# A change to a kernel

A Trainium2 kernel in raw Bass. Each change is traced through the code before it is run; then its result is given, and at the end why.

## The inputs

The reference program's inputs, by name, type and shape:

~~~text
x: float32 [3125, 256]
src: int32 [53125]
dst: int32 [53125]
edge_weight: float32 [53125]
L0_gnn_W0: float32 [128, 256]
L0_gnn_b0: float32 [128]
L0_gnn_W1: float32 [128, 128]
L0_gnn_b1: float32 [128]
L0_mix_wq: float32 [256, 256]
L0_mix_wk: float32 [256, 256]
L0_mix_wv: float32 [256, 256]
L0_mix_wo: float32 [256, 256]
L0_mix_bo: float32 [256]
L0_mix_ln_k_g: float32 [64]
L0_mix_ln_k_b: float32 [64]
L0_mix_ln_v_g: float32 [64]
L0_mix_ln_v_b: float32 [64]
L0_ffn_gate_w: float32 [256, 8]
L0_ffn_gate_b: float32 [8]
L0_ffn_w1: float32 [8, 256, 1024]
L0_ffn_b1: float32 [8, 1024]
L0_ffn_w2: float32 [8, 1024, 256]
L0_ffn_b2: float32 [8, 256]
~~~

## The kernel

This version passes the check below. Parts that the changes do not touch are left out, as marked.

~~~python
from contextlib import ExitStack, contextmanager
import concourse.bass as bass
from concourse import mybir
from concourse.alu_op_type import AluOpType as ALU
F32 = mybir.dt.float32
BF16 = mybir.dt.bfloat16
F16 = mybir.dt.float16
I32 = mybir.dt.int32
ACT = mybir.ActivationFunctionType
AX_X = mybir.AxisListType.X
ds = bass.ds
N = 3125
E = 53125
D = 256
H = 128
P = 128
NT = 25
NE = 8
# ... lines 19 to 23 left out
FMAX = 3.4028234663852886e38
LAST = N - (NT - 1) * P
NP = NT * P
# ... lines 27 to 29 left out
EP = 125
ET = E // EP
B5 = 5
# ... lines 33 to 39 stand in the diff
SLOTS = 5
def ge(eng, semaphore, value):
    if not isinstance(value, int) or value > 0:
        eng.wait_ge(semaphore, value)
def tiles(eng, step):
    for j in range(SLOTS):
        step(j, j)
    with eng.Fori(1, NT // SLOTS) as i:
        for s in range(SLOTS):
            step(i * SLOTS + s, s)
def tiles_ahead(eng, ahead, step):
    ahead(0, 0)
    for j in range(SLOTS):
        ahead(j + 1, (j + 1) % SLOTS)
        step(j, j)
    with eng.Fori(1, NT // SLOTS - 1) as i:
        for s in range(SLOTS):
            ahead(i * SLOTS + s + 1, (s + 1) % SLOTS)
            step(i * SLOTS + s, s)
    for s in range(SLOTS):
        j = NT - SLOTS + s
# ... lines 61 to 66 stand in the diff
        def sb(name, shape, dt=F32):
            return ctx.enter_context(nc.sbuf_tensor(name, shape, dt))
        def sem(name):
            return ctx.enter_context(nc.semaphore(name))
# ... lines 71 to 73 left out
        adj_dram = dram("adj_dram", [NT, P, NP])
        xbuf_dram = dram("xbuf_dram", [NE * XS, D])
        ybuf_dram = dram("ybuf_dram", [NE * XS, D])
        X1 = sb("X1", [P, NT, D])
        XN = sb("XN", [P, NT, D])
        HT = sb("HT", [P, 2, NP])
        ADJ = sb("ADJ", [P, SLOTS, NP])
        P01 = sb("P01", [P, NT, D])
        Y = sb("Y", [P, NT, H])
        stage = sb("stage", [P, SLOTS, D])
# ... lines 84 to 95 left out
        adjf = ADJ[:, :, :].rearrange("p s n -> p (s n)")
# ... lines 97 to 102 left out
        ones_f = sb("ones_f", [P, P])
        ident = sb("ident", [P, P])
        before_f = sb("before_f", [P, P])
        before = sb("before", [P, P], BF16)
# ... lines 107 to 113 left out
        work = sb("work", [P, SLOTS, D])
# ... lines 115 to 129 left out
        wkvT = htf[:, 2944:3968].rearrange("p (c n) -> p c n", c=2)
        wq_n = p01[:, 5104:5616].rearrange("p (r n) -> p r n", r=2)
        woT = p01[:, 5616:6128].rearrange("p (r n) -> p r n", r=2)
        W0T = sb("W0T", [P, 2, H])
        W1T = sb("W1T", [P, H])
        b1T = sb("b1T", [P, F // P, NE])
        gate_w = sb("gate_w", [P, 2, NE])
        rows = sb("rows", [1, 2 * D + NE + 2 * D])
        bo_r = rows[:, 0:D]
        gb1_r = rows[:, D:D + H]
        gate_b = rows[:, D + H:D + H + NE]
# ... lines 141 to 153 left out
        M = sb("M", [P, 2, D])
        nmx = sb("nmx", [P, SLOTS])
        rsum = sb("rsum", [P, SLOTS])
        rrec = sb("rrec", [P, SLOTS])
# ... lines 158 to 160 left out
        tb8 = M[:, 0, 0:NT * NE].rearrange("p (t e) -> p t e", e=NE)
        tc8 = M[:, 1, 0:NT * NE].rearrange("p (t e) -> p t e", e=NE)
        rt = yf[:, 2 * NT * NE:3 * NT * NE].rearrange("p (a t) -> p a t", t=NT)
        sidx = sb("sidx", [P, NT], I32)
        gidx = sb("gidx", [P, NT], I32)
        kp = sb("kp", [P, NT])
        w1s = adjf[:, 0:4096].rearrange("p (s c f) -> p s c f", s=2, c=2)
# ... lines 168 to 180 stand in the diff
        lnr = sb("lnr", [P, NT])
        lna = sb("lna", [P, NT])
        lnb = sb("lnb", [P, NT])
        ps = ctx.enter_context(nc.psum_tensor("ps", [P, 8, 512], F32))
# ... lines 185 to 203 left out
        s_ald = [sem(f"s_ald{i}") for i in range(SLOTS)]
        s_stage = sem("s_stage")
        s_xn = sem("s_xn")
# ... lines 207 to 211 left out
        s_acc = sem("s_acc")
        s_w = sem("s_w")
        s_wt = sem("s_wt")
# ... lines 215 to 222 stand in the diff
        s_hvar = sem("s_hvar")
        s_hroot = sem("s_hroot")
        s_khat = sem("s_khat")
        s_kvt = sem("s_kvt")
        s_kvp = sem("s_kvp")
        s_t1 = sem("s_t1")
# ... lines 229 to 243 stand in the diff
        s_one8 = sem("s_one8")
        s_cnt = sem("s_cnt")
        s_slot = sem("s_slot")
        s_disp = sem("s_disp")
        s_b2 = sem("s_b2")
        s_wl = [sem(f"s_wl{i}") for i in range(2)]
        s_xbt = sem("s_xbt")
        s_xbv = sem("s_xbv")
        s_hid = sem("s_hid")
        s_hidv = sem("s_hidv")
# ... lines 254 to 261 stand in the diff
        m_carry = sem("m_carry")
        m_own = sem("m_own")
# ... lines 264 to 270 left out
        m_store = sem("m_store")
        m_pair = sem("m_pair")
# ... lines 273 to 280 stand in the diff
            count = eng.value_load(rounds[0:1, 0:1], min_val=1, max_val=E // CAP + 1)
            with eng.If(count > 1):
                with eng.Fori(1, count) as k:
# ... lines 284 to 286 left out
        def _(sp):
# ... lines 288 to 291 left out
            half = lambda name: a[name].rearrange("(r p) n -> p r n", p=P)
# ... lines 293 to 304 left out
            sp.dma_start(X1[:, 0:NT - 1, :], a["x"][0:(NT - 1) * P, :].rearrange("(j p) d -> p j d", p=P)).then_inc(s_x, 16)
            sp.wait_ge(s_const, 6)
            sp.dma_start(X1[0:LAST, NT - 1, :], a["x"][(NT - 1) * P:N, :]).then_inc(s_x, 16)
# ... lines 308 to 312 left out
            def store(j, slot):
                sp.wait_ge(s_bev, 7 * (j + 1))
                sp.dma_start(adj_dram[ds(j, 1), :, :].rearrange("a p n -> p (a n)"), ADJ[:, slot, :]).then_inc(s_ast[slot], 16)
# ... lines 316 to 322 left out
            with more_rounds(sp) as k:
# ... lines 324 to 327 left out
                with sp.Fori(0, NT) as j:
                    tile = k * NT + j - NT
                    sp.dma_start(ADJ[:, 0, :], adj_dram[ds(j, 1), :, :].rearrange("a p n -> p (a n)")).then_inc(m_load, 16)
                    sp.wait_ge(m_add, tile * NR + NR)
                    sp.dma_start(adj_dram[ds(j, 1), :, :].rearrange("a p n -> p (a n)"), ADJ[:, 0, :]).then_inc(m_store, 16)
                    sp.wait_ge(m_store, tile * 16 + 16)
                    sp.sem_inc(m_carry, 1)
            for half in range(2):
# ... lines 336 to 343 stand in the diff
                    for j in range(SLOTS):
                        load(i * SLOTS + j, j, False)
            for l in (0, 1):
                def load(j, slot):
                    if l == 0:
                        if isinstance(j, int):
# ... lines 350 to 352 left out
                    else:
                        if isinstance(j, int):
# ... lines 355 to 364 stand in the diff
            def tokens(e, s):
                sp.dma_start(xbs[:, s, :, :], xbuf_dram[ds(e * XS, XS), :].rearrange("(c p) f -> p c f", p=P)).then_inc(s_wl[s], 16)
            def ystore(e, s):
                sp.wait_ge(s_yv, 4 * (e + 1))
                sp.dma_start(ybuf_dram[ds(e * XS, XS), :].rearrange("(c p) f -> p c f", p=P), ybs[:, s, :, :]).then_inc(s_yst[s], 16)
# ... lines 370 to 379 left out
            for s in range(2):
                ystore(NE - 2 + s, s)
# ... lines 382 to 388 stand in the diff
            gp.memset(zeros, 0.0).then_inc(s_zero, 1)
            gp.memset(adjf[0:EP, 0:1600], 0.0).then_inc(s_zero, 1)
            gp.memset(dummy[:, :], 0.0).then_inc(s_zero, 1)
            gp.iota(iota_i, pattern=[[1, 640]], base=0, channel_multiplier=0).then_inc(s_const, 1)
            gp.memset(ones_f[:, :], 1.0).then_inc(s_const, 1)
# ... lines 394 to 400 left out
            gp.memset(X1[:, NT - 1, :], 0.0).then_inc(s_const, 1)
            gp.wait_ge(s_recz, 16)
            gp.wait_ge(s_zero, 3)
            def scatter(b, q):
# ... lines 405 to 409 left out
                for i in range(B5):
                    gp.indirect_dma_start(rec_dram[:, :], bass.IndirectOffsetOnAxis(ap=idx5[:, q, i:i + 1], axis=0),
                                          rec5[:, q, i, :], None, bounds_check=CAP * NG - 1, oob_is_err=False).then_inc(s_scat[q], 16)
            scatter(0, 0)
# ... lines 414 to 431 stand in the diff
            with more_rounds(gp) as k:
                gp.wait_ge(m_idx, k)
# ... lines 434 to 437 left out
                with gp.Fori(0, NB) as b:
# ... lines 439 to 443 left out
                    for i in range(B5):
                        gp.indirect_dma_start(rec_dram[:, :], bass.IndirectOffsetOnAxis(ap=idx5[:, 0, i:i + 1], axis=0),
                                              rec5[:, 0, i, :], None, bounds_check=CAP * NG - 1, oob_is_err=False).then_inc(m_scat, 16)
                    gp.wait_ge(m_scat, b * (16 * B5) + 16 * B5)
                    gp.wait_ge(m_own, batch + 1)
# ... lines 449 to 461 stand in the diff
                n = P if j < NT - 1 else LAST
                gp.indirect_dma_start(xbuf_dram[:, :], bass.IndirectOffsetOnAxis(ap=sidx[0:n, j:j + 1], axis=0),
                                      XN[0:n, j, :], None, bounds_check=NE * XS - 1, oob_is_err=False).then_inc(s_disp, 16)
            for s in range(2):
                gp.wait_ge(s_yst[s], 16 * NE // 2)
# ... lines 467 to 473 stand in the diff
            def batch(b, q, first):
                if not first:
                    act.wait_ge(s_scat[q], 16 * B5 * ((b - q) // 2) if isinstance(b, int) else first_wait(b, q))
# ... lines 477 to 486 left out
            def kv(j, s):
                act.wait_ge(phase["mixa", "prod"], j + 1)
# ... lines 489 to 491 left out
                nc.scalar.activation(sq[:, s, :], bank, ACT.Square).then_inc(s_sq, 1)
# ... lines 493 to 497 left out
            def evac(j, slot, first):
                for q in range(7):
                    w = 4 if q < 6 else 1
                    if q == 0 and not first:
                        act.wait_ge(s_ast[slot], j * 8 if slot == 0 else (j - 1) * 8)
# ... lines 503 to 511 left out
            act.wait_ge(s_xn, NT)
            for half in range(2):
                def st(j, slot, first):
                    if not (first and half == 0):
                        act.wait_ge(s_tile, half * NT + j - SLOTS + 1)
                    nc.scalar.copy(stage[:, slot, :], XN[:, ds(j, 1), :].rearrange("p a d -> p (a d)")).then_inc(s_stage, 1)
                for j in range(SLOTS):
                    st(j, j, True)
                with act.Fori(1, NT // SLOTS) as i:
                    for j in range(SLOTS):
                        st(i * SLOTS + j, j, False)
# ... lines 523 to 530 stand in the diff
                        if isinstance(j, int):
                            act.wait_ge(phase["hn", "turned"], NT)
                            act.wait_ge(phase["hn", "read"], NT)
                        else:
                            act.wait_ge(s_zt[0], j - SLOTS + 1)
                        nc.scalar.copy(stage[:, s, 0:H], Y[:, ds(j, 1), :].rearrange("p a d -> p (a d)")).then_inc(s_stage, 1)
                    else:
                        if isinstance(j, int):
                            act.wait_ge(phase["sm0", "turned"], NT)
                            act.wait_ge(s_sm[0], NT)
# ... lines 541 to 550 stand in the diff
                        nc.scalar.activation(HT[:, 0, c:c + CHUNK], ps[:, q, 0:CHUNK], ACT.Identity, bias=cols[:, 0:1]).then_inc(s_z[l], 1)
                    else:
# ... lines 553 to 584 stand in the diff
            chain = [0]
            def link(ins):
                chain[0] += 1
                ins.then_inc(s_dve, 1)
                dve.wait_ge(s_dve, chain[0])
# ... lines 590 to 625 left out
            v.tensor_copy(ones_b[:, :], ones_f[:, :]).then_inc(s_constv, 1)
            dve.wait_ge(s_zero, 3)
            def onehot(t, slot):
                v.tensor_scalar(oh[:, slot, 0:NG], iota_g[0:EP, 0:NG], key[:, ds(t, 1)], None, ALU.is_equal).then_inc(s_oh, 1)
            def rank(t, i, par, q):
                dve.wait_ge(s_rank, t + 1)
                v.tensor_tensor_reduce(out=junk[:, i % 5, 0:NG], in0=ps[0:EP, 2 * par:2 * par + 2, :].rearrange("p b n -> p (b n)")[:, 0:NG],
                                       in1=oh[:, i % 5, 0:NG], scale=1.0, scalar=0.0, op0=ALU.mult, op1=ALU.add,
                                       accum_out=pos5[:, q, i % 5:i % 5 + 1]).then_inc(s_rankrd, 1)
# ... lines 635 to 662 left out
            v.tensor_reduce(pmax[:, :], pos_all, AX_X, ALU.max).then_inc(s_max, 1)
# ... lines 664 to 670 left out
            with dve.Fori(0, NT) as j:
                v.bn_stats(bst[:, ds(j, 1), :].rearrange("p a d -> p (a d)"), X1[:, ds(j, 1), :].rearrange("p a d -> p (a d)")).then_inc(s_stats, 1)
            dve.wait_ge(s_stats, NT)
            norm_scale(0)
            with dve.Fori(0, NT) as j:
                v.tensor_scalar(XN[:, ds(j, 1), :].rearrange("p a d -> p (a d)"), X1[:, ds(j, 1), :].rearrange("p a d -> p (a d)"),
                                lnm[:, ds(j, 1)], lnr[:, ds(j, 1)], ALU.subtract, ALU.mult).then_inc(s_xn, 1)
# ... lines 678 to 694 left out
            v.memset(zpad[:, :], 0.0).then_inc(s_wtv, 1)
            def turn(tag):
                def step(j, s):
                    dve.wait_ge(phase[tag, "turned"], j + 1)
                    ge(dve, phase[tag, "prod"], j - SLOTS + 1)
                    v.tensor_copy(work[:, s, :], ps[:, s, 0:D]).then_inc(phase[tag, "xt"], 1)
                return step
            def hsum(j, s):
                dve.wait_ge(s_sq, j + 1)
                v.tensor_reduce(hvar[:, ds(j * NH, NH)], sq[:, s, :].rearrange("p (h d) -> p h d", d=HD), AX_X, ALU.add).then_inc(s_hred, 1)
            tiles_ahead(dve, turn("mixa"), hsum)
# ... lines 706 to 714 left out
            def normed(j, s):
                ge(dve, s_kvt, j - SLOTS + 1)
                v.tensor_tensor(khat[:, s, :].rearrange("p (h d) -> p h d", d=HD),
                                KC[:, ds(j, 1), :].rearrange("p a (h d) -> p (a h) d", d=HD),
                                hrs[:, ds(j * NH, NH)].unsqueeze(2).to_broadcast([P, NH, HD]), ALU.mult).then_inc(s_khat, 1)
# ... lines 720 to 744 left out
            v.tensor_copy(work[:, 1, :], ps[:, 1, 0:D]).then_inc(s_t1v, 1)
            dve.wait_ge(s_m, 1)
            v.tensor_copy(M[:, 0, :], ps[:, 2, 0:D])
            v.tensor_copy(M[:, 1, :], ps[:, 3, 0:D]).then_inc(s_mv, 1)
            def mixed(j, s):
                dve.wait_ge(phase["mixb", "prod"], j + 1)
                xj = X1[:, ds(j, 1), :].rearrange("p a d -> p (a d)")
                v.tensor_tensor(xj, xj, ps[:, 5 + s % 3, 0:D], ALU.add).then_inc(phase["mixb", "read"], 1)
            tiles_ahead(dve, turn("mixb"), mixed)
            dve.wait_ge(s_recl, 16)
            def pair(j, jr, first):
                if not (first and jr < 5):
                    dve.wait_ge(s_bmm, j * NR + (jr - 4))
                f = jr % 5
# ... lines 759 to 766 left out
            with more_rounds(dve) as k:
                v.tensor_scalar(pos_all, pos_all, -float(CAP), None, ALU.add).then_inc(m_dve, 1)
                dve.wait_ge(m_dve, k * 3 - 2)
                v.tensor_scalar(big_all, pos_all, 0.0, 1.0e8, ALU.is_lt, ALU.mult).then_inc(m_dve, 1)
# ... lines 771 to 775 left out
                with dve.Fori(0, NT) as j:
# ... lines 777 to 779 left out
                    with dve.Fori(0, NR) as r:
# ... lines 781 to 785 left out
                        part = ADJ[:, 0, :].rearrange("p (r g) -> p r g", g=NR)[:, :, ds(r, 1)].rearrange("p r a -> p (r a)")
                        v.tensor_tensor(part, part, ps[:, 7, 0:P], ALU.add).then_inc(m_add, 1)
# ... lines 788 to 823 stand in the diff
                v.tensor_scalar(XN[:, ds(j, 1), :].rearrange("p a d -> p (a d)"), X1[:, ds(j, 1), :].rearrange("p a d -> p (a d)"),
                                lnm[:, ds(j, 1)], lnr[:, ds(j, 1)], ALU.subtract, ALU.mult).then_inc(s_xn2, 1)
            def logit(j, s):
                dve.wait_ge(phase["gate", "prod"], j + 1)
                v.tensor_copy(LG[:, ds(j, 1), :].rearrange("p a d -> p (a d)"), ps[:, 5 + s % 3, 0:NE]).then_inc(phase["gate", "read"], 1)
            tiles_ahead(dve, turn("gate"), logit)
            dve.wait_ge(phase["gate", "read"], NT)
# ... lines 831 to 861 left out
            link(v.memset(big[:, :], 10000.0))
            link(v.memset(nbig[:, :], -10000.0))
            v.engine_nop().then_inc(s_slot, 1)
            def yblock(e, s):
                for c in range(4):
                    n = min(P, CAPX - c * P)
# ... lines 868 to 894 stand in the diff
            def ranks(t, i, par, first):
                acc = ps[0:EP, 2 * par:2 * par + 2, :].rearrange("p b n -> p (b n)")
# ... lines 897 to 900 left out
                for n, (lhs, s) in enumerate(((notbefore, (i - 2) % 5), (ones_b, (i - 1) % 5), (before, i % 5))):
                    for c0, c1 in ((0, 512), (512, NG)):
                        last = nc.tensor.matmul(acc[:, c0:c1], lhs[0:EP, 0:EP], oh[:, s, c0:c1],
                                                start=bool(start and n == 0), stop=True, skip_group_check=True)
                last.then_inc(s_rank, 1)
# ... lines 906 to 919 left out
            nc.tensor.transpose(ps[0:1, 7, 0:EP], pmax[:, :], ident[0:EP, 0:EP]).then_inc(s_max, 1)
            pe.wait_ge(s_w, 16 * NWL)
            def flip(dst, src, n=P):
                return nc.tensor.transpose(dst, src, ident[0:n, 0:n])
            for w, name in enumerate((wk_n, wv_n)):
                for r in range(2):
                    for c in range(2):
                        flip(ps[:, c, w * D + r * P:w * D + (r + 1) * P], name[:, r, c * P:(c + 1) * P]).then_inc(s_wt, 1)
            for r in range(2):
                for c in range(2):
                    flip(ps[:, 2, c * D + r * P:c * D + (r + 1) * P], wo_n[:, r, c * P:(c + 1) * P]).then_inc(s_wt, 1)
            for c in range(2):
                flip(ps[:, 3, c * P:(c + 1) * P], W0_n[:, c * P:(c + 1) * P]).then_inc(s_wt, 1)
            flip(ps[:, 3, 2 * P:3 * P], W1_n).then_inc(s_wt, 1)
# ... lines 934 to 945 stand in the diff
                    pe.wait_ge(phase[tag, "xt"], j + 1)
                    ge(pe, read, j - 1)
                    o = ps[:, 5 + s % 3, 0:width]
                    nc.tensor.matmul(o, work[:, s, 0:P], weight[:, 0, :], start=True, stop=False)
                    last = nc.tensor.matmul(o, work[:, s, P:2 * P], weight[:, 1, :], start=False, stop=bias is None)
                    if bias is not None:
                        last = nc.tensor.matmul(o, ones_f[0:1, :], bias, start=False, stop=True)
# ... lines 953 to 959 stand in the diff
                for c in range(2):
                    kh = khat[:, s, c * P:(c + 1) * P]
                    nc.tensor.matmul(ps[:, 4 + c, 0:P], kh, khat[:, s, D + c * P:D + (c + 1) * P], start=first, stop=True, skip_group_check=True)
                    nc.tensor.matmul(ps[:, 2 + c, 0:1], kh, ones_f[:, 0:1], start=first, stop=True, skip_group_check=True)
                nc.tensor.matmul(ps[:, 6, 0:D], ones_f[:, :], khat[:, s, D:2 * D], start=first, stop=True, skip_group_check=True).then_inc(s_kvt, 1)
            tiles(pe, kvprod)
            pe.wait_ge(s_kvp, 1)
            for c in range(2):
                last = nc.tensor.matmul(ps[:, c, 0:D], kvp[:, c, :], wq_n[:, c, :], start=True, stop=True)
            last.then_inc(s_t1, 1)
            pe.wait_ge(s_t1v, 1)
            for i in range(2):
                for c in range(2):
# ... lines 973 to 979 stand in the diff
                blocks(j, False)
            pe.wait_ge(s_bev, 7 * NT)
            with more_rounds(pe) as k:
                with pe.Fori(0, NG) as g:
# ... lines 984 to 987 left out
            def spmm1(half):
                def tile(j, slot, loaded, first):
                    pe.wait_ge(s_ald[slot], loaded)
                    pe.wait_ge(s_stage, half * NT + j + 1)
                    for dd in range(2):
                        for q in range(4):
                            last = nc.tensor.matmul(ps[:, dd * 4 + q, 0:CHUNK], stage[:, slot, dd * H:(dd + 1) * H],
                                                    ADJ[:, slot, q * CHUNK:(q + 1) * CHUNK], start=first, stop=True, skip_group_check=True)
                    last.then_inc(s_tile, 1)
                if half == 0:
                    pe.wait_ge(s_bev, 7 * NT)
                else:
                    pe.wait_ge(s_acc, 8)
                r = NT // SLOTS
                for j in range(SLOTS):
                    tile(j, j, (half * r + 1) * 16, j == 0)
                with pe.Fori(1, r) as i:
                    for j in range(SLOTS):
# ... lines 1006 to 1019 stand in the diff
                    k = (2 + l) * (NT // SLOTS)
                    pe.wait_ge(s_ald[s], (k + 1) * 16 if isinstance(j, int) else (ztile.i + k + 1) * 16)
                    pe.wait_ge(s_stage, (2 + l) * NT + j + 1)
                    first = isinstance(j, int) and j == 0
                    for q in range(8):
                        last = nc.tensor.matmul(ps[:, q, 0:CHUNK], stage[:, s, 0:H], ADJ[:, s, q * CHUNK:(q + 1) * CHUNK],
                                                start=first, stop=True, skip_group_check=True)
                    last.then_inc(s_zt[l], 1)
                for j in range(SLOTS):
                    ztile(j, j)
                with pe.Fori(1, NT // SLOTS) as i:
# ... lines 1031 to 1061 stand in the diff
                    for c in range(2):
# ... lines 1063 to 1081 stand in the diff
def kernel(**inputs):
    import numpy as np
# ... lines 1084 to 1095 left out
~~~

## The check

Each version is built for the chip and then run in the instruction-level simulator with its race detector on. The run must end, and the outputs must be finite and agree with the reference within bounds. A version can fail by a data race, a semaphore race, a deadlock, NaN or inf, wrong values, a read of memory that it has not written, or a refusal by the build. The simulator fills memory that was never written with NaN and refuses most reads of bytes that still belong to an earlier tile.

## Change 1, to the kernel above

~~~diff
--- before.py
+++ after.py
@@ -33,7 +33,7 @@
 NB = ET // B5
 OHW = NG
 MAGIC = float(1.5 * 2 ** 23)
-CHUNK = 400
+CHUNK = 391
 EPS = 1e-5
 NWL = 18
 NTR = 24
@@ -61,6 +61,12 @@
         if j + 1 < NT:
             ahead(j + 1, (s + 1) % SLOTS)
         step(j, s)
+def straight_ahead(ahead, step):
+    ahead(0, 0)
+    for j in range(NT):
+        if j + 1 < NT:
+            ahead(j + 1, (j + 1) % SLOTS)
+        step(j, j % SLOTS)
 def graph_program(nc, a, out):
     ctx = ExitStack()
     with ctx:
@@ -168,13 +174,16 @@
         w2s = adjf[:, 4096:8192].rearrange("p (s c f) -> p s c f", s=2, c=8)
         xbs = adjf[:, 8192:10240].rearrange("p (s c f) -> p s c f", s=2, c=4)
         xbT = adjf[:, 10240:12288].rearrange("p (s c f) -> p s c f", s=2, c=2)
-        b2_r = adjf[0:1, 12288:12288 + NE * D]
+        b2_b = adjf[:, 12288:12288 + NE * D]
         hmT = htf[:, 0:4096].rearrange("p (c f) -> p c f", c=8)
         ybs = htf[:, 4096:6144].rearrange("p (s c f) -> p s c f", s=2, c=4)
         G = P01
         big = sb("big", [P, 1])
         nbig = sb("nbig", [P, 1])
         zpad = sb("zpad", [P, 1])
+        sums = sb("sums", [P, NT])
+        check = sb("check", [P, 1])
+        odd = sb("odd", [1, 1], I32)
         nanm = work[:, 0:2, :].bitcast(I32)
         bst = sb("bst", [P, NT, 6])
         lnm = sb("lnm", [P, NT])
@@ -215,8 +224,9 @@
         s_wtv = sem("s_wtv")
         s_xz = sem("s_xz")
         phase = {}
-        for tag in ("mixa", "mixb", "hn", "sm0", "sm1", "gate"):
-            for what in ("staged", "turned", "xt", "prod", "read"):
+        for tag, steps in (("mixa", "turned xt prod"), ("mixb", "turned xt prod read"), ("gate", "turned xt prod read"),
+                           ("hn", "turned read"), ("sm0", "turned"), ("sm1", "turned")):
+            for what in steps.split():
                 phase[tag, what] = sem(f"{tag}_{what}")
         s_sq = sem("s_sq")
         s_hred = sem("s_hred")
@@ -229,15 +239,15 @@
         s_t1v = sem("s_t1v")
         s_m = sem("s_m")
         s_mv = sem("s_mv")
-        s_bo = sem("s_bo")
         s_z = {l: sem(f"s_z{l}") for l in (0, 1)}
         s_zt = {l: sem(f"s_zt{l}") for l in (0, 1)}
         s_nm = {l: sem(f"s_nm{l}") for l in (0, 1)}
         s_ex = {l: sem(f"s_ex{l}") for l in (0, 1)}
         s_rr = {l: sem(f"s_rr{l}") for l in (0, 1)}
         s_sm = {l: sem(f"s_sm{l}") for l in (0, 1)}
-        s_sum = sem("s_sum")
-        s_tanh = sem("s_tanh")
+        s_sum = [sem(f"s_sum{l}") for l in (0, 1)]
+        s_tanh = [sem(f"s_tanh{l}") for l in (0, 1)]
+        s_x1h = sem("s_x1h")
         s_x1 = sem("s_x1")
         s_xn2 = sem("s_xn2")
         s_exp8 = sem("s_exp8")
@@ -254,8 +264,7 @@
         s_y = sem("s_y")
         s_yv = sem("s_yv")
         s_yst = [sem(f"s_yst{i}") for i in range(2)]
-        s_gat = sem("s_gat")
-        s_yk = sem("s_yk")
+        s_gat = [sem(f"s_gat{j}") for j in range(NT)]
         s_max = sem("s_max")
         s_rounds = sem("s_rounds")
         m_dve = sem("m_dve")
@@ -273,8 +282,10 @@
         m_mm = sem("m_mm")
         m_add = sem("m_add")
         s_fin = sem("s_fin")
-        s_cdve = sem("s_cdve")
-        s_dbg = sem("s_dbg")
+        s_check = sem("s_check")
+        s_odd = sem("s_odd")
+        s_fixed = sem("s_fixed")
+        s_again = sem("s_again")
         s_out = sem("s_out")
         @contextmanager
         def more_rounds(eng):
@@ -336,8 +347,8 @@
                 def load(j, slot, first):
                     if not (first and half == 0):
                         sp.wait_ge(s_tile, half * NT + j - SLOTS + 1)
-                    sp.dma_start(ADJ[:, slot, 0:NP // 2],
-                                 adj_dram[ds(j, 1), :, half * (NP // 2):(half + 1) * (NP // 2)].rearrange("a p n -> p (a n)")).then_inc(s_ald[slot], 16)
+                    sp.dma_start(ADJ[:, slot, 0:4 * CHUNK],
+                                 adj_dram[ds(j, 1), :, half * 4 * CHUNK:(half + 1) * 4 * CHUNK].rearrange("a p n -> p (a n)")).then_inc(s_ald[slot], 16)
                 for j in range(SLOTS):
                     load(j, j, True)
                 with sp.Fori(1, NT // SLOTS) as i:
@@ -355,10 +366,10 @@
                             sp.wait_ge(s_zt[0], NT - SLOTS + 1 + j)
                         else:
                             sp.wait_ge(s_zt[1], j - SLOTS + 1)
-                    sp.dma_start(ADJ[:, slot, :], adj_dram[ds(j, 1), :, :].rearrange("a p n -> p (a n)")).then_inc(s_ald[slot], 16)
+                    sp.dma_start(ADJ[:, slot, 0:8 * CHUNK], adj_dram[ds(j, 1), :, 0:8 * CHUNK].rearrange("a p n -> p (a n)")).then_inc(s_ald[slot], 16)
                 tiles(sp, load)
             sp.wait_ge(s_zt[1], NT)
-            sp.dma_start(b2_r, a["L0_ffn_b2"].rearrange("(a e) d -> a (e d)", a=1)).then_inc(s_b2, 16)
+            sp.dma_start(b2_b, a["L0_ffn_b2"].rearrange("e d -> (e d)").partition_broadcast(P)).then_inc(s_b2, 16)
             def weights(e, s):
                 sp.dma_start(w1s[:, s, :, :], a["L0_ffn_w1"][ds(e, 1), :, :].rearrange("a (c p) f -> p (a c) f", p=P)).then_inc(s_wl[s], 16)
                 sp.dma_start(w2s[:, s, :, :], a["L0_ffn_w2"][ds(e, 1), :, :].rearrange("a (c p) f -> p (a c) f", p=P)).then_inc(s_wl[s], 16)
@@ -382,7 +393,14 @@
             for j in range(NT):
                 sp.wait_ge(s_fin, j + 1)
                 n = P if j < NT - 1 else LAST
-                sp.dma_start(out[j * P:j * P + n, :], X1[0:n, j, :]).then_inc(s_out, 16)
+                sp.dma_start(out[j * P:j * P + n, :], XN[0:n, j, :]).then_inc(s_out, 16)
+            sp.wait_ge(s_odd, 1)
+            with sp.If(sp.value_load(odd[0:1, 0:1], min_val=0, max_val=1) > 0):
+                for j in range(NT):
+                    n = P if j < NT - 1 else LAST
+                    sp.wait_ge(s_fixed, j + 1)
+                    sp.dma_start(out[j * P:j * P + n, :], XN[0:n, j, :]).then_inc(s_again, 16)
+                sp.wait_ge(s_again, 16 * NT)
             sp.wait_ge(s_out, 16 * NT)
         @block.gpsimd
         def _(gp):
@@ -414,18 +432,6 @@
             with gp.Fori(0, NB // 2) as m:
                 scatter(m * 2 + 1, 1)
                 scatter(m * 2 + 2, 0)
-            def staging(tag, source, ready):
-                def step(j, s):
-                    ready(j)
-                    ge(gp, phase[tag, "turned"], j - SLOTS + 1)
-                    gp.tensor_copy(*source(j, s)).then_inc(phase[tag, "staged"], 1)
-                return step
-            def flat(t):
-                return t.rearrange("p a d -> p (a d)")
-            gp.wait_ge(s_xn, NT)
-            tiles(gp, staging("mixa", lambda j, s: (stage[:, s, :], flat(XN[:, ds(j, 1), :])), lambda j: None))
-            gp.wait_ge(phase["mixa", "turned"], NT)
-            tiles(gp, staging("mixb", lambda j, s: (stage[:, s, :], flat(XN[:, ds(j, 1), :])), lambda j: None))
             gp.wait_ge(s_ast[0], 16 * (NT // 2 + 1))
             gp.wait_ge(s_ast[1], 16 * (NT // 2))
             gp.wait_ge(s_rounds, 1)
@@ -449,13 +455,6 @@
                 gp.wait_ge(m_recl, k * 16)
                 gp.sem_inc(m_carry, 1)
                 gp.inc_swdge_sem([m_scat], [16 * ET], mode="sub")
-            gp.wait_ge(s_acc, 16)
-            tiles(gp, staging("hn", lambda j, s: (stage[:, s, :].rearrange("p (c n) -> p c n", c=2), HT[:, :, ds(j * P, P)]), lambda j: None))
-            for l in (0, 1):
-                gp.wait_ge(s_z[l], 8)
-                tiles(gp, staging(f"sm{l}", lambda j, s: (stage[:, s, 0:P], HT[:, 0, ds(j * P, P)]), lambda j: None))
-            gp.wait_ge(s_xn2, NT)
-            tiles(gp, staging("gate", lambda j, s: (stage[:, s, :], flat(XN[:, ds(j, 1), :])), lambda j: None))
             gp.wait_ge(s_slot, 1)
             gp.wait_ge(s_xz, 64)
             for j in range(NT):
@@ -467,7 +466,7 @@
             for j in range(NT):
                 n = P if j < NT - 1 else LAST
                 gp.indirect_dma_start(G[0:n, j, :], None, ybuf_dram[:, :],
-                                      bass.IndirectOffsetOnAxis(ap=gidx[0:n, j:j + 1], axis=0)).then_inc(s_gat, 16)
+                                      bass.IndirectOffsetOnAxis(ap=gidx[0:n, j:j + 1], axis=0)).then_inc(s_gat[j], 16)
         @block.scalar
         def _(act):
             act.wait_ge(s_prep, 1)
@@ -523,8 +522,17 @@
                 act.wait_ge(s_tile, (half + 1) * NT)
                 for dd in range(2):
                     for q in range(4):
-                        c = half * 1600 + q * CHUNK
+                        c = (half * 4 + q) * CHUNK
                         nc.scalar.copy(HT[:, dd, c:c + CHUNK], ps[:, dd * 4 + q, 0:CHUNK]).then_inc(s_acc, 1)
+            def tanh(l):
+                def step(j, s):
+                    act.wait_ge(s_sum[l], j + 1)
+                    t = P01[:, ds(j, 1), l * H:(l + 1) * H].rearrange("p a d -> p (a d)")
+                    nc.scalar.activation(t, t, ACT.Tanh).then_inc(s_tanh[l], 1)
+                return step
+            def tanh0(j, s):
+                act.wait_ge(s_sum[0], j + 1)
+                nc.scalar.activation(work[:, s, 0:H], work[:, s, 0:H], ACT.Tanh).then_inc(s_tanh[0], 1)
             for l in (0, 1):
                 def st(j, s):
                     if l == 0:
@@ -541,10 +549,14 @@
                         else:
                             act.wait_ge(s_zt[1], j - SLOTS + 1)
                         nc.scalar.copy(stage[:, s, 0:H], P01[:, ds(j, 1), 0:H].rearrange("p a d -> p (a d)")).then_inc(s_stage, 1)
-                tiles(act, st)
+                for j in range(SLOTS):
+                    st(j, j)
+                if l == 1:
+                    tiles(act, tanh0)
+                with act.Fori(1, NT // SLOTS) as i:
+                    for j in range(SLOTS):
+                        st(i * SLOTS + j, j)
                 act.wait_ge(s_zt[l], NT)
-                if l == 1:
-                    act.wait_ge(phase["sm0", "staged"], NT)
                 for q in range(8):
                     c = q * CHUNK
                     if l == 0:
@@ -553,32 +565,36 @@
                         nc.scalar.copy(HT[:, 0, c:c + CHUNK], ps[:, q, 0:CHUNK]).then_inc(s_z[l], 1)
                 def ex(j, s):
                     act.wait_ge(s_nm[l], j + 1)
-                    ge(act, s_sm[l], j - SLOTS + 1)
-                    nc.scalar.activation(work[:, s, 0:H], ps[:, 5 + s % 3, 0:H], ACT.Exp, bias=nmx[:, s:s + 1],
+                    ge(act, s_sm[0] if l == 0 else s_sum[1], j - SLOTS + 1)
+                    nc.scalar.activation(work[:, s, 0:H], ps[:, s % 3, 0:H], ACT.Exp, bias=nmx[:, s:s + 1],
                                          accum_out=rsum[:, s:s + 1]).then_inc(s_ex[l], 1)
-                tiles(act, ex)
-            def tanh(j, s):
-                act.wait_ge(s_sum, j + 1)
-                nc.scalar.activation(work[:, s, :], work[:, s, :], ACT.Tanh).then_inc(s_tanh, 1)
-            tiles(act, tanh)
+                if l == 0:
+                    tiles(act, ex)
+                else:
+                    tiles_ahead(act, ex, tanh(1))
             act.wait_ge(s_var, 2)
             nc.scalar.activation(lnr[:, :], lnb[:, :], ACT.Sqrt).then_inc(s_root, 1)
             act.wait_ge(s_exp8, 1)
             nc.scalar.activation(ta8, tb8, ACT.Exp).then_inc(s_exp8, 1)
-            def expert(e, s):
+            def rows_out(e, s):
                 for c in range(2):
                     act.wait_ge(s_xbt, 2 * e + c + 1)
                     nc.scalar.copy(xbT[:, s, c, :], ps[:, c, :]).then_inc(s_xbv, 1)
+            def hidden(e):
                 for f in range(8):
                     act.wait_ge(s_hid, 8 * e + f + 1)
                     if f == 0:
                         ge(act, s_y, 4 * e)
                     nc.scalar.activation(hmT[:, f, 0:CAPX], ps[:, 2 + f % 3, 0:CAPX], ACT.Relu, bias=b1T[:, f, ds(e, 1)]).then_inc(s_hidv, 1)
-            expert(0, 0)
-            expert(1, 1)
+            rows_out(0, 0)
+            hidden(0)
+            rows_out(1, 1)
             with act.Fori(1, NE // 2) as i:
-                expert(i * 2, 0)
-                expert(i * 2 + 1, 1)
+                hidden(i * 2 - 1)
+                rows_out(i * 2, 0)
+                hidden(i * 2)
+                rows_out(i * 2 + 1, 1)
+            hidden(NE - 1)
         @block.vector
         def _(dve):
             v = nc.vector
@@ -788,36 +804,49 @@
                         dve.wait_ge(m_add, block_n + 1)
             def hrow(j, s):
                 dve.wait_ge(phase["hn", "turned"], j + 1)
-                v.tensor_copy(XN[:, ds(j, 1), :].rearrange("p a d -> p (a d)"), ps[:, s, 0:D]).then_inc(phase["hn", "xt"], 1)
-                v.tensor_copy(Y[:, ds(j, 1), :].rearrange("p a d -> p (a d)"), ps[:, s, D:D + H]).then_inc(phase["hn", "read"], 1)
-            tiles(dve, hrow)
+                v.tensor_copy(XN[:, j, :], ps[:, s, 0:D])
+                v.tensor_copy(Y[:, j, :], ps[:, s, D:D + H]).then_inc(phase["hn", "read"], 1)
+            for j in range(NT):
+                hrow(j, j % 7)
             for l in (0, 1):
                 def mx(j, s):
                     dve.wait_ge(phase[f"sm{l}", "turned"], j + 1)
                     ge(dve, s_ex[l], j - SLOTS + 1)
-                    v.tensor_reduce(nmx[:, s:s + 1], ps[:, 5 + s % 3, 0:H], AX_X, ALU.max, negate=True).then_inc(s_nm[l], 1)
+                    v.tensor_reduce(nmx[:, s:s + 1], ps[:, s % 3, 0:H], AX_X, ALU.max, negate=True).then_inc(s_nm[l], 1)
                 def scaled(j, s):
                     dve.wait_ge(s_ex[l], j + 1)
                     v.reciprocal(rrec[:, s:s + 1], rsum[:, s:s + 1]).then_inc(s_rr[l], 1)
                     dve.wait_ge(s_rr[l], j + 1)
-                    v.tensor_scalar(P01[:, ds(j, 1), l * H:(l + 1) * H].rearrange("p a d -> p (a d)"), work[:, s, 0:H],
-                                    rrec[:, s:s + 1], None, ALU.mult).then_inc(s_sm[l], 1)
+                    o = P01[:, ds(j, 1), l * H:(l + 1) * H].rearrange("p a d -> p (a d)")
+                    if l == 0:
+                        v.tensor_scalar(o, work[:, s, 0:H], rrec[:, s:s + 1], None, ALU.mult).then_inc(s_sm[0], 1)
+                    else:
+                        v.scalar_tensor_tensor(out=o, in0=work[:, s, 0:H], scalar=rrec[:, s:s + 1],
+                                               in1=XN[:, ds(j, 1), H:2 * H].rearrange("p a d -> p (a d)"),
+                                               op0=ALU.mult, op1=ALU.add).then_inc(s_sum[1], 1)
                 tiles_ahead(dve, mx, scaled)
-            def summed(j, s):
-                if isinstance(j, int) and j < SLOTS:
-                    dve.wait_ge(s_sm[1], NT)
-                else:
-                    dve.wait_ge(s_x1, j - SLOTS + 1)
-                v.tensor_tensor(work[:, s, :], P01[:, ds(j, 1), :].rearrange("p a d -> p (a d)"),
-                                XN[:, ds(j, 1), :].rearrange("p a d -> p (a d)"), ALU.add).then_inc(s_sum, 1)
+                if l == 0:
+                    def summed(j, s):
+                        if isinstance(j, int) and j < SLOTS:
+                            dve.wait_ge(s_sm[0], NT)
+                        else:
+                            dve.wait_ge(s_x1h, j - SLOTS + 1)
+                        v.tensor_tensor(work[:, s, 0:H], P01[:, ds(j, 1), 0:H].rearrange("p a d -> p (a d)"),
+                                        XN[:, ds(j, 1), 0:H].rearrange("p a d -> p (a d)"), ALU.add).then_inc(s_sum[0], 1)
+                    def added0(j, s):
+                        dve.wait_ge(s_tanh[0], j + 1)
+                        xj = X1[:, ds(j, 1), 0:H].rearrange("p a d -> p (a d)")
+                        v.tensor_tensor(xj, xj, work[:, s, 0:H], ALU.add).then_inc(s_x1h, 1)
+                    tiles_ahead(dve, summed, added0)
             def added(j, s):
-                dve.wait_ge(s_tanh, j + 1)
-                xj = X1[:, ds(j, 1), :].rearrange("p a d -> p (a d)")
-                v.tensor_tensor(xj, xj, work[:, s, :], ALU.add).then_inc(s_x1, 1)
-            tiles_ahead(dve, summed, added)
-            dve.wait_ge(s_x1, NT)
-            with dve.Fori(0, NT) as j:
+                dve.wait_ge(s_tanh[1], j + 1)
+                xj = X1[:, ds(j, 1), H:2 * H].rearrange("p a d -> p (a d)")
+                v.tensor_tensor(xj, xj, P01[:, ds(j, 1), H:2 * H].rearrange("p a d -> p (a d)"), ALU.add).then_inc(s_x1, 1)
+            def stats(j, s):
+                dve.wait_ge(s_x1, j + 1)
                 v.bn_stats(bst[:, ds(j, 1), :].rearrange("p a d -> p (a d)"), X1[:, ds(j, 1), :].rearrange("p a d -> p (a d)")).then_inc(s_stats, 1)
+            dve.wait_ge(s_x1h, NT)
+            tiles_ahead(dve, added, stats)
             dve.wait_ge(s_stats, 2 * NT)
             norm_scale(1)
             with dve.Fori(0, NT) as j:
@@ -868,27 +897,40 @@
                     dve.wait_ge(s_y, 4 * e + c + 1)
                     if c == 0:
                         ge(dve, s_yst[s], 16 * ((e - s) // 2) if isinstance(e, int) else yblock.turns)
-                    v.tensor_copy(ybs[0:n, s, c, :], ps[0:n, 5 + c % 2, 0:D]).then_inc(s_yv, 1)
+                    v.tensor_tensor(ybs[0:n, s, c, :], ps[0:n, 5 + c % 2, 0:D], b2_b[0:n, ds(e * D, D)], ALU.add).then_inc(s_yv, 1)
             link(v.memset(ybs, 0.0))
+            link(v.memset(sums[:, :], 0.0))
+            dve.wait_ge(s_b2, 16)
             yblock(0, 0)
             yblock(1, 1)
             with dve.Fori(1, NE // 2) as i:
                 yblock.turns = i * 16
                 yblock(i * 2, 0)
                 yblock(i * 2 + 1, 1)
-            c0 = chain[0]
-            dve.wait_ge(s_gat, 16 * NT)
             for j in range(NT):
                 n = P if j < NT - 1 else LAST
-                g = G[0:n, j, :]
-                link(v.tensor_scalar(g, g, kp[0:n, j:j + 1], None, ALU.mult))
-                v.tensor_scalar(nanm[0:n, 0, :], g, FMAX, None, ALU.is_gt)
-                link(v.tensor_scalar(nanm[0:n, 1, :], g, -FMAX, None, ALU.is_lt))
-                link(v.copy_predicated(g, nanm[0:n, 0, :], big[0:n, :].to_broadcast([n, D])))
-                link(v.copy_predicated(g, nanm[0:n, 1, :], nbig[0:n, :].to_broadcast([n, D])))
-                link(v.tensor_tensor(nanm[0:n, 0, :], g, g, ALU.not_equal))
-                link(v.copy_predicated(g, nanm[0:n, 0, :], zpad[0:n, :].to_broadcast([n, D])))
-                v.tensor_tensor(X1[0:n, j, :], X1[0:n, j, :], g, ALU.add).then_inc(s_fin, 1)
+                dve.wait_ge(s_gat[j], 16)
+                v.scalar_tensor_tensor(out=XN[0:n, j, :], in0=G[0:n, j, :], scalar=kp[0:n, j:j + 1], in1=X1[0:n, j, :],
+                                       op0=ALU.mult, op1=ALU.add, accum_out=sums[0:n, j:j + 1]).then_inc(s_fin, 1)
+            dve.wait_ge(s_fin, NT)
+            link(v.tensor_scalar(sums[:, :], sums[:, :], 0.0, None, ALU.mult))
+            v.tensor_reduce(check[:, :], sums[:, :], AX_X, ALU.add).then_inc(s_check, 1)
+            dve.wait_ge(s_check, 2)
+            v.tensor_scalar(odd[:, :], ps[0:1, 0, 0:1], 0.0, None, ALU.not_equal).then_inc(s_odd, 1)
+            dve.wait_ge(s_odd, 1)
+            with dve.If(dve.value_load(odd[0:1, 0:1], min_val=0, max_val=1) > 0):
+                dve.wait_ge(s_out, 16 * NT)
+                for j in range(NT):
+                    n = P if j < NT - 1 else LAST
+                    g = G[0:n, j, :]
+                    link(v.tensor_scalar(g, g, kp[0:n, j:j + 1], None, ALU.mult))
+                    link(v.tensor_scalar(nanm[0:n, 0, :], g, FMAX, None, ALU.is_gt))
+                    link(v.tensor_scalar(nanm[0:n, 1, :], g, -FMAX, None, ALU.is_lt))
+                    link(v.copy_predicated(g, nanm[0:n, 0, :], big[0:n, :].to_broadcast([n, D])))
+                    link(v.copy_predicated(g, nanm[0:n, 1, :], nbig[0:n, :].to_broadcast([n, D])))
+                    link(v.tensor_tensor(nanm[0:n, 0, :], g, g, ALU.not_equal))
+                    link(v.copy_predicated(g, nanm[0:n, 0, :], zpad[0:n, :].to_broadcast([n, D])))
+                    v.tensor_tensor(XN[0:n, j, :], X1[0:n, j, :], g, ALU.add).then_inc(s_fixed, 1)
         @block.tensor
         def _(pe):
             pe.wait_ge(s_constv, 1)
@@ -934,12 +976,12 @@
             for f in range(8):
                 flip(ps[:, 4, f * NE:(f + 1) * NE], b1_n[:, f * P:(f + 1) * P], NE).then_inc(s_wt, 1)
             nc.tensor.matmul(ps[:, 4, 64:64 + 2 * HD], ones_f[0:1, :], rows[:, 2 * D + NE:2 * D + NE + 2 * HD], start=True, stop=True).then_inc(s_wt, 1)
-            def turns(tag):
+            def turns(tag, ready):
                 def step(j, s):
-                    pe.wait_ge(phase[tag, "staged"], j + 1)
+                    pe.wait_ge(ready, j + 1)
                     ge(pe, phase[tag, "xt"], j - SLOTS + 1)
-                    flip(ps[:, s, 0:P], stage[:, s, 0:P])
-                    flip(ps[:, s, P:2 * P], stage[:, s, P:2 * P]).then_inc(phase[tag, "turned"], 1)
+                    flip(ps[:, s, 0:P], XN[:, j, 0:P])
+                    flip(ps[:, s, P:2 * P], XN[:, j, P:2 * P]).then_inc(phase[tag, "turned"], 1)
                 return step
             def product(tag, weight, width, bias, read):
                 def step(j, s):
@@ -953,7 +995,7 @@
                     last.then_inc(phase[tag, "prod"], 1)
                 return step
             pe.wait_ge(s_wtv, 1)
-            tiles_ahead(pe, turns("mixa"), product("mixa", wkvT, 2 * D, None, s_sq))
+            straight_ahead(turns("mixa", s_xn), product("mixa", wkvT, 2 * D, None, s_sq))
             def kvprod(j, s):
                 pe.wait_ge(s_khat, j + 1)
                 first = isinstance(j, int) and j == 0
@@ -973,7 +1015,7 @@
                     last = nc.tensor.matmul(ps[:, 2 + i, 0:D], work[:, c, i * P:(i + 1) * P], woT[:, c, :], start=(c == 0), stop=(c == 1))
             last.then_inc(s_m, 1)
             pe.wait_ge(s_mv, 1)
-            tiles_ahead(pe, turns("mixb"), product("mixb", M, D, bo_r, phase["mixb", "read"]))
+            straight_ahead(turns("mixb", s_xn), product("mixb", M, D, bo_r, phase["mixb", "read"]))
             pe.wait_ge(phase["mixb", "read"], NT)
             blocks(0, True)
             with pe.Fori(1, NT) as j:
@@ -1006,14 +1048,15 @@
                         tile(i * SLOTS + j, j, (i + half * r + 1) * 16, False)
             spmm1(0)
             spmm1(1)
-            def hrows(j, s):
-                pe.wait_ge(phase["hn", "staged"], j + 1)
-                ge(pe, phase["hn", "read"], j - SLOTS + 1)
-                flip(ps[:, s, 0:P], stage[:, s, 0:P])
-                flip(ps[:, s, P:2 * P], stage[:, s, P:2 * P])
-                nc.tensor.matmul(ps[:, s, D:D + H], stage[:, s, 0:P], W0T[:, 0, :], start=True, stop=False, skip_group_check=True)
-                nc.tensor.matmul(ps[:, s, D:D + H], stage[:, s, P:2 * P], W0T[:, 1, :], start=False, stop=True, skip_group_check=True).then_inc(phase["hn", "turned"], 1)
-            tiles(pe, hrows)
+            pe.wait_ge(s_acc, 16)
+            for j in range(NT):
+                b = j % 7
+                ge(pe, phase["hn", "read"], j - 6)
+                t = [HT[:, c, j * P:(j + 1) * P] for c in range(2)]
+                flip(ps[:, b, 0:P], t[0])
+                flip(ps[:, b, P:2 * P], t[1])
+                nc.tensor.matmul(ps[:, b, D:D + H], t[0], W0T[:, 0, :], start=True, stop=False, skip_group_check=True)
+                nc.tensor.matmul(ps[:, b, D:D + H], t[1], W0T[:, 1, :], start=False, stop=True, skip_group_check=True).then_inc(phase["hn", "turned"], 1)
             pe.wait_ge(phase["hn", "read"], NT)
             for l in (0, 1):
                 def ztile(j, s):
@@ -1031,31 +1074,31 @@
                     ztile.i = i
                     for s in range(SLOTS):
                         ztile(i * SLOTS + s, s)
-                pe.wait_ge(s_z[l], 8)
-                def logits(j, s):
-                    pe.wait_ge(phase[f"sm{l}", "staged"], j + 1)
+                for j in range(NT):
+                    pe.wait_ge(s_z[l], min(max(3, (j * P + P - 1) // CHUNK + 1), 8))
                     ge(pe, s_ex[l], j - 1)
-                    o = ps[:, 5 + s % 3, 0:H]
+                    o = ps[:, j % SLOTS % 3, 0:H]
+                    t = HT[:, 0, j * P:(j + 1) * P]
                     if l == 0:
-                        nc.tensor.transpose(o, stage[:, s, 0:H], ident[:, :]).then_inc(phase["sm0", "turned"], 1)
+                        flip(o, t).then_inc(phase["sm0", "turned"], 1)
                     else:
-                        nc.tensor.matmul(o, stage[:, s, 0:H], W1T[:, :], start=True, stop=False)
+                        nc.tensor.matmul(o, t, W1T[:, :], start=True, stop=False)
                         nc.tensor.matmul(o, ones_f[0:1, :], gb1_r, start=False, stop=True).then_inc(phase["sm1", "turned"], 1)
-                tiles(pe, logits)
                 pe.wait_ge(s_ex[l], NT)
-            tiles_ahead(pe, turns("gate"), product("gate", gate_w, NE, gate_b, phase["gate", "read"]))
+            straight_ahead(turns("gate", s_xn2), product("gate", gate_w, NE, gate_b, phase["gate", "read"]))
             pe.wait_ge(s_one8, 1)
             oh8 = OH8[:, :, :].rearrange("p t e -> p (t e)")
             nc.tensor.matmul(ps[:, 0, 0:NT * NE], upto[:, :], oh8, start=True, stop=True)
             nc.tensor.matmul(ps[:, 1, 0:NT * NE], ones_f[:, :], oh8, start=True, stop=True).then_inc(s_cnt, 1)
-            pe.wait_ge(s_b2, 16)
             pe.wait_ge(s_slot, 1)
-            def expert(e, s, loaded):
+            def rows_in(e, s, loaded):
                 pe.wait_ge(s_wl[s], loaded)
+                ge(pe, s_xbv, 2 * e)
                 for c in range(2):
                     for b in range(4):
                         last = flip(ps[:, c, b * P:(b + 1) * P], xbs[:, s, b, c * P:(c + 1) * P])
                     last.then_inc(s_xbt, 1)
+            def up(e, s):
                 pe.wait_ge(s_xbv, 2 * e + 2)
                 for f in range(8):
                     ge(pe, s_hidv, 8 * e + f - 2)
@@ -1063,19 +1106,30 @@
                         last = nc.tensor.matmul(ps[:, 2 + f % 3, 0:CAPX], w1s[:, s, c, f * P:(f + 1) * P], xbT[:, s, c, 0:CAPX],
                                                 start=(c == 0), stop=(c == 1))
                     last.then_inc(s_hid, 1)
+            def down(e, s):
                 pe.wait_ge(s_hidv, 8 * e + 8)
                 for c in range(4):
                     n = min(P, CAPX - c * P)
                     ge(pe, s_yv, 4 * e + c - 1)
                     o = ps[0:n, 5 + c % 2, 0:D]
                     for f in range(8):
-                        nc.tensor.matmul(o, hmT[:, f, c * P:c * P + n], w2s[:, s, f, :], start=(f == 0), stop=False)
-                    nc.tensor.matmul(o, ones_f[0:1, 0:n], b2_r[:, ds(e * D, D)], start=False, stop=True).then_inc(s_y, 1)
-            expert(0, 0, 48)
-            expert(1, 1, 48)
+                        last = nc.tensor.matmul(o, hmT[:, f, c * P:c * P + n], w2s[:, s, f, :], start=(f == 0), stop=(f == 7))
+                    last.then_inc(s_y, 1)
+            rows_in(0, 0, 48)
+            up(0, 0)
+            rows_in(1, 1, 48)
+            down(0, 0)
             with pe.Fori(1, NE // 2) as i:
-                expert(i * 2, 0, (i + 1) * 48)
-                expert(i * 2 + 1, 1, (i + 1) * 48)
+                up(i * 2 - 1, 1)
+                rows_in(i * 2, 0, (i + 1) * 48)
+                down(i * 2 - 1, 1)
+                up(i * 2, 0)
+                rows_in(i * 2 + 1, 1, (i + 1) * 48)
+                down(i * 2, 0)
+            up(NE - 1, 1)
+            down(NE - 1, 1)
+            pe.wait_ge(s_check, 1)
+            nc.tensor.matmul(ps[0:1, 0, 0:1], check[:, :], ones_f[:, 0:1], start=True, stop=True).then_inc(s_check, 1)
 _INS = ["x", "src", "dst", "edge_weight", "L0_gnn_W0", "L0_gnn_b0", "L0_gnn_W1", "L0_gnn_b1", "L0_mix_wq", "L0_mix_wk", "L0_mix_wv",
         "L0_mix_wo", "L0_mix_bo", "L0_mix_ln_k_g", "L0_mix_ln_k_b", "L0_mix_ln_v_g", "L0_mix_ln_v_b", "L0_ffn_gate_w", "L0_ffn_gate_b",
         "L0_ffn_w1", "L0_ffn_b1", "L0_ffn_w2", "L0_ffn_b2"]
~~~

### Trace

1. The hunks, in order.
- `CHUNK` 400 → 391; `straight_ahead` added.
- `b2_r` (one row) becomes `b2_b` = `adjf[:, 12288:14336]`. `sums`, `check` and `odd` are new.
- Semaphores: the "staged" family goes; `s_sum` and `s_tanh` are split by layer; `s_x1h`, 25 `s_gat`, `s_check`, `s_odd`, `s_fixed`, `s_again` are added.
- SP: adjacency loads of 1564 and 3128 columns, broadcast b2, output from `XN`, a conditional second output.
- gpsimd: all staging removed; one gather semaphore per tile.
- ACT: `tanh0` placed inside layer 1's staging, `tanh(1)` fused with `ex`, experts split into `rows_out`/`hidden`.
- DVE: `hrow` over 7 banks, softmax banks `s % 3`, sums split by half, stats fused, b2 added in `yblock`, new final pass.
- PE: transposes directly from `XN`/`HT`, logits behind staggered `s_z` waits, experts pipelined, one check matmul.

2. CHUNK and loads. 8*391 = 3128 ≥ 3125, and each bank holds 391 ≤ 512 columns. Half 0 loads 0:1564 and half 1 loads 1564:3128. `spmm1` reads `ADJ` up to 4*391 = 1564, and `ztile` up to 3128, equal to what is loaded. The ACT offset `(half * 4 + q) * CHUNK` matches. No real node column is lost.

3. Does anything read `HT` past 3128? Tile 24 reads columns 3072:3200. Columns 3128:3200 (output rows 56..127, all above node 3124) are no longer written by the evacuation. In `HT[:, 0]` they are flat 3128:3200, inside `wkvT = htf[:, 2944:3968]`, which holds finite weights. In `HT[:, 1]` they are flat 6328:6400. The printed lines show no writer there; the aliases in lines 115 to 129 are left out. Finite leftovers would be harmless: rows 56..127 of tile 24 meet zero adjacency rows as contraction lanes, and a softmax of finite values is finite. Never-written bytes would be NaN, and the check can fail a read of memory that was not written. This stays open on hidden lines.

4. Direct transposes from `XN`. `turns("mixa", s_xn)` waits `s_xn` ≥ j+1, incremented by the instruction that writes tile j. Bank s = j%5 waits `xt` ≥ j-4: j=5 needs 1, j=24 needs 20. `j` is an int, so `XN[:, j, ...]` is plain. For mixb, banks 0..3 are free after `s_mv` and `s_t1v`. `hrow` overwrites `XN` only after hn "turned", which follows the earlier PE reads in PE order; the Trainium skill's TensorE page says matmuls complete in program order.

5. hn over seven banks. PE waits read ≥ j-6; j=7 reuses bank 0 and needs read 1; j=24 uses bank 3, last used by j=17, and needs 18. `pe.wait_ge(s_acc, 16)` frees all banks and completes the evacuation into `HT`. Each bank's product group uses columns 256:384 with its own start; the transposes do not accumulate. Closed.

6. Logits. `min(max(3, ...), 8)`: j=0 gives 3, freeing banks 0, 1, 2 while ACT still reads 3..7. j=3 ends at column 511, 511//391+1 = 2, so 3 is enough. j=12 ends at 1663 and gives 5. j=24 gives 9, capped to 8. Banks run 0,1,2,0,1,0,1,2: j=5 reuses j=3's bank and waits `s_ex` ≥ 4, which is ex(3); `ex` waits `s_nm`, so `mx` has read too. Both DVE and ACT use `s % 3` with the same s. Does layer 1's `HT` write meet layer 0's transposes? ACT waited `phase["sm0", "turned"]` ≥ 25 in its first `st`.

7. Layer 0 sums. ACT order in layer 1: five `st`, all `tanh0`, the rest of `st`. DVE after layer 0's `scaled` runs `summed`/`added0`, needing only `s_tanh[0]`. The five `st` need `s_sm[0]` ≥ 25, already sent. summed(5) waits `s_x1h` ≥ 1 and added0(0) was issued before it; summed(24) needs 20. PE waits for stage(5) meanwhile and nobody in the tanh chain needs PE. No cycle. `work` for layer 1's `ex(0)` is free, since `s_nm[1]` comes from DVE after all `added0`, which waited on their tanh.

8. Layer 1. ACT: ex(0), ex(1), tanh(0), ex(2)... DVE: mx(0), mx(1), scaled(0), mx(2)... ex(1) needs nm 2, issued before scaled(0). ex(5) needs `s_sum[1]` ≥ 1. `P01[..., H:2H]` is written by `scaled`, rewritten by tanh after `s_sum[1]`, read by `added` after `s_tanh[1]`. `stats` waits `s_x1` ≥ j+1, and the first halves are behind `s_x1h` ≥ 25. `s_stats` then reaches 50.

9. Waits removed with the gpsimd staging. The dispatch read of `XN` lost its `s_xn2` wait. It still waits `s_slot`; DVE sent that after gate "read" ≥ 25, which PE reached only after seeing `s_xn2` ≥ 25. Ordered through that chain. `stage` now has ACT as its only writer.

10. Experts. PE: in0, up0, in1, down0, up1, in2, down1, up2, in3, down2, ..., up7, down7. ACT: out0, hid0, out1, hid1, out2, hid2, out3, ..., hid7. in2 needs `s_xbv` ≥ 4, from out1, before hid1. hid1 needs `s_y` ≥ 4, from down0. up1 at f=0 asks only `s_hidv` ≥ 6 although bank 2 needs evacuation 7; down0's `pe.wait_ge(s_hidv, 8 * e + 8)` precedes it, and likewise for each later `up`. down(e) at c=0 waits `s_yv` ≥ 4e-1, which is c=2 of e-1, same bank 5. in2 needs slot 0 reloaded, requiring down0 only; in3 requires down1, already issued. SP's exact waits in lines 370 to 379 are left out, but the tail `ystore(NE - 2 + s, s)` fits a lag of two.

11. b2. 14336 ≤ 16000 columns. SP writes after `s_zt[1]` ≥ 25; DVE waits `s_b2`. `yblock` has one PSUM input and one SBUF input, both from partition 0: legal.

12. Final pass. `s_gat[j]` ≥ 16 is one DMA on one semaphore. `XN` overwrite: dispatch reads precede the token loads, expert results, stores and gathers, so they are ordered if the hidden token wait covers `s_disp`. `sums` is zeroed first, covering rows 53..127 of column 24. `s_check`: PE waits 1, only DVE can supply it; DVE waits 2, PE's matmul. Bank 0 is free, since up7 waited `s_xbv` ≥ 16. `odd` becomes 0 for finite data; SP and DVE read it after `s_odd`, and both skip the body. In the body DVE waits `s_out` before rewriting `XN`.

13. Semaphores: about 12 more in net; the total cannot be formed, but the printed names leave room. The `sums`, `check` and `odd` tiles are about 110 bytes.

14. Weighing. Every printed ordering closes. The riskiest new access is tile 24's read of `HT[:, 1, 3128:3200]`: half its leftover bytes are covered by the `wkvT` line, the other half only by aliases left out. If those bytes were never written, the failure would be an unwritten read. No printed line shows that failure, so the forecast is a pass with this reservation.

Verdict before the run: it passes the check (chance of passing: 66 in 100).

### Result

The version read memory that it had not written, or went out of bounds.

~~~text
RuntimeError: Attempt to read data for sbuf tensor HT (id: 8) accessed memory that's partially uninitialized
~~~

## Trying a fix

Step 3 left this open. The message's `HT`, "partially uninitialized", fits tile 24 reading columns 3128:3200 in the `hn` loop, likely `HT[:, 1, 3128:3200]`, after `CHUNK = 391`. A repair must fill both tails before `s_acc` reaches 16; ACT already writes `HT` at that point.

~~~diff
--- before.py
+++ after.py
@@ -521,4 +521,7 @@
                         st(i * SLOTS + j, j, False)
                 act.wait_ge(s_tile, (half + 1) * NT)
+                if half == 1:
+                    for dd in range(2):
+                        nc.scalar.copy(HT[:, dd, 8 * CHUNK:NP], zpad[:, :].to_broadcast([P, NP - 8 * CHUNK]))
                 for dd in range(2):
                     for q in range(4):
~~~

The two copies write 72 zero columns each, and the eight ACT copies behind them carry `s_acc` to 16, which PE awaits before the `hn` loop. They stand where the old 400-column copies wrote the tails, after `s_tile` 50, so earlier aliases are dead. `zpad` was set long before, ordered through DVE and PE. No count changes. The risks are the broadcast source on ACT and a second fault in the large later hunks. Chance of passing: 77 in 100.

The patched version passed the check.

The run bears out the zero fill: it cures the fault that the check reported. It was not run on a chip. It adds two small ACT copies and gives up no hunk; each hunk alone is not proven. "before `s_acc` reaches 16" is too strict: the fill needs only to be ordered after the last use of the earlier aliases on those bytes and before the `hn` loop's read of them. "must fill both tails" is too strict as well. The plane 0 tail lies in `wkvT[:, 0, :]`, which the `mixa` product reads earlier and which must therefore have been written already, so only the plane 1 tail lacked a writer. Since the patch fills both, the run alone does not name the plane. That earlier aliases are dead there rests partly on left-out lines.

## Why change 1 failed

The rule, that a read of memory not written can fail the check, comes from the check and the message. Before the change 8*400 = 3200 = `NP`, so the evacuation filled the whole span. After it the evacuation ends at column 3128, while tile 24 of the `hn` loop still reads up to column 3200 in both planes. Nothing printed had written the plane 1 part; that no alias in lines 115 to 129 had either is inferred from the message and the patched run.

On a chip (not run) the bytes would be leftovers. They feed rows 56..127 of tile 24, contraction lanes in `ztile`; finite leftovers meeting zero adjacency rows likely do nothing, NaN patterns would spread. Harm is unclear.

The trace in hindsight. Step 3 found the exact place, flat 6328:6400 in plane 1, but left the matter open, and step 14 turned that into a forecast of a pass. The printed lines pointed the other way. `wkvT` ends at 3968, `hmT` at 4096 and `ybs` at 6144, all short of 6328, and the last two are written only in the expert phase, after the read. Step 14 also says that half the leftover bytes of `HT[:, 1, 3128:3200]` lie under `wkvT`. None do: `wkvT` covers only the plane 0 gap, so the whole plane 1 gap had no printed writer.

Step 2's "No real node column is lost" is true but answers only the values, not the width that is read. Step 6 capped tile 24's wait from 9 to 8 without drawing the point that a ninth chunk would be needed to cover its last columns. The net 12 semaphores of step 13, the 5-slot waits of steps 4 and 7 and the `s % 3` bank reuse of step 6 hold on recount.

To carry over. When a chunk size is cut so that chunks no longer cover a padded buffer, compare the written extent (here 8 * `CHUNK`) with the widest later read (here `NP`) in every plane, and name an earlier writer for the remainder, add a fill ordered before the read, or narrow the read.
